# A change to a kernel

A Trainium2 kernel in Tile. Each change is traced through the code before it is run; then its result is given, and at the end why.

## The inputs

The reference program's inputs, by name, type and shape:

~~~text
x: float32 [128, 128, 512]
adj: bool [128, 128, 128]
L0_gnn_map_w: float32 [512, 512]
L0_gnn_map_b: float32 [512]
L0_gnn_q_w: float32 [512, 512]
L0_gnn_q_b: float32 [512]
L0_gnn_k_w: float32 [512, 512]
L0_gnn_k_b: float32 [512]
L0_gnn_gcn_map_w: float32 [512, 512]
L0_gnn_gcn_map_b: float32 [512]
L0_gnn_gcn_W: float32 [64, 64]
L1_gnn_Wq: float32 [512, 256]
L1_gnn_Wk: float32 [512, 256]
L1_gnn_Wv: float32 [512, 256]
L1_gnn_Wo: float32 [256, 512]
L1_gnn_bo: float32 [512]
~~~

## The kernel

This version passes the check below.

~~~python
from contextlib import ExitStack
import concourse.bass as bass
import concourse.tile as tile
from concourse import mybir
from concourse.masks import make_identity
from concourse._compat import with_exitstack
F32 = mybir.dt.float32
U8 = mybir.dt.uint8
AF = mybir.ActivationFunctionType
ALU = mybir.AluOpType
AX = mybir.AxisListType
PSUM = bass.MemoryType.PSUM
P = 128
NEG = -1.0e30
@with_exitstack
def kernel_body(
    ctx: ExitStack,
    tc: tile.TileContext,
    x: bass.AP,
    adj: bass.AP,
    map_w: bass.AP,
    map_wT: bass.AP,
    map_b: bass.AP,
    q_wT: bass.AP,
    q_b: bass.AP,
    k_wT: bass.AP,
    k_b: bass.AP,
    gcn_w: bass.AP,
    gcn_b: bass.AP,
    gcn_WT: bass.AP,
    wq: bass.AP,
    wk: bass.AP,
    wv: bass.AP,
    wo: bass.AP,
    bo: bass.AP,
    out: bass.AP,
):
    nc = tc.nc
    B, S, D = x.shape
    KC = D // P
    DK = 64
    H0 = D // DK
    PR = H0 // 2
    INNER = wq.shape[1]
    H1 = INNER // DK
    IC = INNER // P
    G = 2
    T = G * S
    NB = B // G
    SCALE = 1.0 / 8.0
    const = ctx.enter_context(tc.tile_pool(name="const", bufs=1))
    ps = ctx.enter_context(tc.tile_pool(name="ps", bufs=2, space=PSUM))
    ps2 = ctx.enter_context(tc.tile_pool(name="ps2", bufs=3, space=PSUM))
    def mm_bank(name):
        return ps.tile([P, 512], F32, tag="bank", name=name)
    ident = const.tile([P, P], F32, name="ident")
    make_identity(nc, ident)
    mhalf = const.tile([P, G * H0], F32, name="mhalf")
    nc.gpsimd.memset(mhalf, -0.5)
    w_map = const.tile([P, KC, D], F32, name="w_map")
    w_q = const.tile([P, KC, D], F32, name="w_q")
    w_k = const.tile([P, KC, D], F32, name="w_k")
    w_g = const.tile([P, KC, D], F32, name="w_g")
    w_q1 = const.tile([P, KC, INNER], F32, name="w_q1")
    w_k1 = const.tile([P, KC, INNER], F32, name="w_k1")
    w_v1 = const.tile([P, KC, INNER], F32, name="w_v1")
    w_o1 = const.tile([P, IC, D], F32, name="w_o1")
    b_m = const.tile([P, D], F32, name="b_m")
    b_g = const.tile([P, D], F32, name="b_g")
    b_o = const.tile([P, D], F32, name="b_o")
    b_q = const.tile([P, KC], F32, name="b_q")
    b_k = const.tile([P, KC], F32, name="b_k")
    nc.sync.dma_start(out=w_map, in_=map_wT.rearrange("(c p) o -> p c o", p=P))
    nc.sync.dma_start(out=b_m, in_=map_b[None, :].broadcast_to([P, D]))
    nc.scalar.dma_start(out=b_o, in_=bo[None, :].broadcast_to([P, D]))
    nc.scalar.dma_start(out=w_q1, in_=wq.rearrange("(c p) o -> p c o", p=P))
    nc.scalar.dma_start(out=w_k1, in_=wk.rearrange("(c p) o -> p c o", p=P))
    nc.scalar.dma_start(out=w_v1, in_=wv.rearrange("(c p) o -> p c o", p=P))
    nc.scalar.dma_start(out=w_o1, in_=wo.rearrange("(c p) o -> p c o", p=P))
    nc.vector.tensor_scalar_mul(w_q1, w_q1, SCALE)
    with tc.tile_pool(name="prep", bufs=1) as prep:
        mw = prep.tile([P, KC, D], F32, name="mw")
        nc.sync.dma_start(out=mw, in_=map_w.rearrange("(c p) i -> p c i", p=P))
        bm_col = prep.tile([P, KC], F32, name="bm_col")
        nc.sync.dma_start(out=bm_col, in_=map_b.rearrange("(c p) -> p c", p=P))
        for nm, srcT, bias, w_dst, b_dst, sc in (
            ("q", q_wT, q_b, w_q, b_q, SCALE),
            ("k", k_wT, k_b, w_k, b_k, 1.0),
        ):
            wT = prep.tile([P, KC, D], F32, name=f"wT_{nm}")
            nc.sync.dma_start(out=wT, in_=srcT.rearrange("(c p) o -> p c o", p=P))
            b_col = prep.tile([P, KC], F32, name=f"b_col_{nm}")
            nc.sync.dma_start(out=b_col, in_=bias.rearrange("(c p) -> p c", p=P))
            for ic in range(KC):
                pw = mm_bank(f"pw_{nm}_{ic}")
                for dc in range(KC):
                    nc.tensor.matmul(
                        pw,
                        lhsT=mw[:, dc, ic * P : (ic + 1) * P],
                        rhs=wT[:, dc, :],
                        start=(dc == 0),
                        stop=(dc == KC - 1),
                    )
                nc.scalar.mul(w_dst[:, ic, :], pw, sc)
            pb = mm_bank(f"pb_{nm}")
            for oc in range(KC):
                for dc in range(KC):
                    nc.tensor.matmul(
                        pb[:, oc : oc + 1],
                        lhsT=wT[:, dc, oc * P : (oc + 1) * P],
                        rhs=bm_col[:, dc : dc + 1],
                        start=(dc == 0),
                        stop=(dc == KC - 1),
                    )
            nc.vector.tensor_add(b_dst, pb[:, :KC], b_col)
            if sc != 1.0:
                nc.vector.tensor_scalar_mul(b_dst, b_dst, sc)
        gw = prep.tile([P, KC, D], F32, name="gw")
        nc.sync.dma_start(out=gw, in_=gcn_w.rearrange("(c p) i -> p c i", p=P))
        gb_col = prep.tile([P, KC], F32, name="gb_col")
        nc.sync.dma_start(out=gb_col, in_=gcn_b.rearrange("(c p) -> p c", p=P))
        bd = prep.tile([P, P], F32, name="bd")
        nc.vector.memset(bd, 0.0)
        for j in range(2):
            nc.sync.dma_start(out=bd[j * DK : (j + 1) * DK, j * DK : (j + 1) * DK], in_=gcn_WT)
        gb_wide = prep.tile([P, KC, P], F32, name="gb_wide")
        nc.vector.tensor_copy(gb_wide, gb_col[:, :, None].broadcast_to([P, KC, P]))
        for ic in range(KC + 1):
            pg = mm_bank(f"pg_{ic}")
            for c in range(KC):
                nc.tensor.matmul(
                    pg[:, c * P : (c + 1) * P],
                    lhsT=gw[:, c, ic * P : (ic + 1) * P] if ic < KC else gb_wide[:, c, :],
                    rhs=bd,
                    start=True,
                    stop=True,
                )
            nc.scalar.copy(w_g[:, ic, :] if ic < KC else b_g, pg)
    keep4 = ctx.enter_context(tc.tile_pool(name="keep4", bufs=4))
    keep3 = ctx.enter_context(tc.tile_pool(name="keep3", bufs=3))
    keep2 = ctx.enter_context(tc.tile_pool(name="keep2", bufs=2))
    work3 = ctx.enter_context(tc.tile_pool(name="work3", bufs=3))
    work2 = ctx.enter_context(tc.tile_pool(name="work2", bufs=2))
    small = ctx.enter_context(tc.tile_pool(name="small", bufs=6))
    W = DK + 2
    sems = []
    for i in range(2):
        t = const.tile([P, G, H0, W], F32, name=f"sem{i}")
        nc.vector.memset(t[:, :, :, DK:], 1.0)
        sems.append(t)
    def rsqrt(dst, src, n, floor, eps):
        op, by = (ALU.max, floor) if eps is None else (ALU.add, eps)
        nc.vector.tensor_scalar(dst, src, by, None, op)
        nc.gpsimd.tensor_tensor(dst, dst, mhalf[:, :n], ALU.pow)
    def normed(xg, nm):
        st = small.tile([P, nc.vector.BN_STATS_DIM], F32, tag="st", name=f"st_{nm}")
        nc.vector.bn_stats(st, xg)
        mv = small.tile([P, nc.vector.BN_AGGR_DIM], F32, tag="mv", name=f"mv_{nm}")
        nc.vector.bn_aggr(mv, st)
        rstd = small.tile([P, 1], F32, tag="rstd", name=f"rstd_{nm}")
        rsqrt(rstd, mv[:, 1:2], 1, None, 1e-5)
        hn = work3.tile([P, D], F32, tag="hn", name=f"hn_{nm}")
        nc.vector.tensor_scalar(hn, xg, mv[:, 0:1], rstd, ALU.subtract, ALU.mult)
        return hn
    def transposed(src, dst, relu, nm):
        pt = ps2.tile([P, G, KC, S], F32, tag="two", name=f"pt_{nm}")
        for g in range(G):
            for c in range(KC):
                nc.tensor.transpose(pt[:, g, c, :], src[g][:, c * P : (c + 1) * P], ident)
        if relu:
            nc.scalar.activation(dst, pt, AF.Relu)
        else:
            nc.scalar.copy(dst, pt)
    class Block:
        def __init__(self, b):
            self.b = b
            self.f = {}
        def cols(self, g):
            return slice(g * S, (g + 1) * S)
        def load(self):
            b = self.b
            self.xt = keep4.tile([P, G, D], F32, tag="xt", name=f"xt_{b}")
            nc.sync.dma_start(out=self.xt, in_=x[b * G : (b + 1) * G].rearrange("g s d -> s g d"))
            self.at = keep2.tile([P, G, S], U8, tag="at", name=f"at_{b}")
            nc.sync.dma_start(out=self.at, in_=adj[b * G : (b + 1) * G].rearrange("g s t -> s g t"))
        def masks(self):
            b = self.b
            self.neg1 = keep4.tile([P, G, S], F32, tag="neg1", name=f"neg1_{b}")
            nc.vector.tensor_scalar(self.neg1, self.at, 0.0, NEG, ALU.is_equal, ALU.mult)
            self.neg0 = keep2.tile([P, G, S], F32, tag="neg0", name=f"neg0_{b}")
            nc.vector.tensor_scalar(self.neg0, self.at, 0.0, NEG, ALU.not_equal, ALU.mult)
            self.free0 = keep2.tile([P, G], F32, tag="free0", name=f"free0_{b}")
            nc.vector.tensor_scalar(self.free0, self.at[:, :, 0], 0.0, None, ALU.is_equal)
        def norm0(self, g):
            self.f["hn0", g] = normed(self.xt[:, g, :], f"0_{self.b}_{g}")
        def h0(self):
            self.hT = keep2.tile([P, G, KC, S], F32, tag="hT", name=f"hT_{self.b}")
            transposed([self.f["hn0", g] for g in range(G)], self.hT, True, f"h0_{self.b}")
        def m(self, g):
            b = self.b
            pm = mm_bank(f"pm_{b}_{g}")
            for c in range(KC):
                nc.tensor.matmul(
                    pm,
                    lhsT=self.hT[:, g, c, :],
                    rhs=w_map[:, c, :],
                    start=(c == 0),
                    stop=(c == KC - 1),
                )
            m = work2.tile([P, D], F32, tag="m", name=f"m_{b}_{g}")
            nc.vector.tensor_add(m, pm, b_m)
            n = work3.tile([P, D], F32, tag="n", name=f"n_{b}_{g}")
            nc.scalar.activation(n, m, AF.Square)
            rn = small.tile([P, H0], F32, tag="rn", name=f"rn_{b}_{g}")
            nc.vector.tensor_reduce(rn, n.rearrange("p (h d) -> p h d", d=DK), AX.X, ALU.add)
            rsqrt(rn, rn, H0, 1e-16, None)
            nc.gpsimd.tensor_tensor(
                n.rearrange("p (h d) -> p h d", d=DK),
                m.rearrange("p (h d) -> p h d", d=DK),
                rn[:, :, None].broadcast_to([P, H0, DK]),
                ALU.mult,
            )
            self.f["n", g] = n
        def nT_of(self):
            self.nT = keep2.tile([P, G, PR, S], F32, tag="nT", name=f"nT_{self.b}")
            transposed([self.f["n", g] for g in range(G)], self.nT, False, f"n_{self.b}")
        def qk(self, nm, w, bias, half):
            if half == 0:
                self.f[nm] = keep2.tile([P, KC, T], F32, tag=nm, name=f"{nm}_{self.b}")
            pq = mm_bank(f"p{nm}_{self.b}_{half}").rearrange("p (c t) -> p c t", t=T)
            for j in range(2):
                oc = 2 * half + j
                for c in range(KC):
                    nc.tensor.matmul(
                        pq[:, j, :],
                        lhsT=w[:, c, oc * P : (oc + 1) * P],
                        rhs=self.hT[:, :, c, :],
                        start=(c == 0),
                        stop=(c == KC - 1),
                    )
            nc.vector.tensor_add(
                self.f[nm][:, 2 * half : 2 * half + 2, :],
                pq,
                bias[:, 2 * half : 2 * half + 2, None].broadcast_to([P, 2, T]),
            )
        def q0(self, half):
            self.qk("qT", w_q, b_q, half)
        def k0(self, half):
            self.qk("kT", w_k, b_k, half)
        def sem(self, g):
            pv = mm_bank(f"pv_{self.b}_{g}")
            for c in range(KC):
                nc.tensor.matmul(
                    pv,
                    lhsT=self.hT[:, g, c, :],
                    rhs=w_g[:, c, :],
                    start=(c == 0),
                    stop=(c == KC - 1),
                )
            nc.vector.tensor_add(
                sems[self.b % 2][:, g, :, :DK],
                pv.rearrange("p (h d) -> p h d", d=DK),
                b_g.rearrange("p (h d) -> p h d", d=DK),
            )
        def pairs(self, dst, lT, rT):
            for p in range(dst.shape[2]):
                for par in range(2):
                    rows = slice(par * DK, (par + 1) * DK)
                    nc.tensor.matmul(
                        dst[:, par, p, :], lhsT=lT(rows, p), rhs=rT(rows, p), start=True, stop=True
                    )
        def scores0(self, g):
            b, f, cols = self.b, self.f, self.cols(g)
            psc = ps2.tile([P, 2, PR, S], F32, tag="two", name=f"psc_{b}_{g}")
            self.pairs(psc, lambda r, p: f["qT"][r, p, cols], lambda r, p: f["kT"][r, p, cols])
            s = work3.tile([P, H0, S], F32, tag="s", name=f"s_{b}_{g}")
            nc.vector.tensor_add(
                s,
                psc.rearrange("p a c t -> p (a c) t"),
                self.neg0[:, g, None, :].broadcast_to([P, H0, S]),
            )
            mx = small.tile([P, H0], F32, tag="mx", name=f"mx_{b}_{g}")
            nc.vector.tensor_reduce(mx, s, AX.X, ALU.max, negate=True)
            z = small.tile([P, H0], F32, tag="z", name=f"z_{b}_{g}")
            f["s", g], f["mx", g], f["z", g] = s, mx, z
        def exps0(self, g, part):
            s, mx, z = (self.f[k, g] for k in ("s", "mx", "z"))
            for i in range(part * PR, (part + 1) * PR):
                h = 2 * (i % PR) + i // PR
                nc.scalar.activation(
                    s[:, i, :], s[:, i, :], AF.Exp, bias=mx[:, i : i + 1], accum_out=z[:, h : h + 1]
                )
        def near(self, g):
            b, f = self.b, self.f
            nT = self.nT
            pc = ps2.tile([P, 2, PR, S], F32, tag="two", name=f"pc_{b}_{g}")
            self.pairs(pc, lambda r, p: nT[r, g, p, :], lambda r, p: nT[r, g, p, :])
            s = f["s", g]
            nc.vector.scalar_tensor_tensor(
                s, pc.rearrange("p a c t -> p (a c) t"), 0.1, s, ALU.is_gt, ALU.mult
            )
        def near_T(self, g):
            pt = ps2.tile([P, H0, S], F32, tag="two", name=f"pt_{self.b}_{g}")
            for i in range(H0):
                nc.tensor.transpose(pt[:, i, :], self.f["s", g][:, i, :], ident)
            nearT = work2.tile([P, H0, S], F32, tag="nearT", name=f"nearT_{self.b}_{g}")
            nc.scalar.copy(nearT, pt)
            self.f["nearT", g] = nearT
        def mix0(self, g):
            b, f = self.b, self.f
            po = ps2.tile([P, H0, S], F32, tag="two", name=f"po_{b}_{g}")
            for h in range(H0):
                for half in range(2):
                    rows = slice(half * DK, (half + 1) * DK)
                    nc.tensor.matmul(
                        po[rows, h, :W],
                        lhsT=f["nearT", g][:, (h % 2) * PR + h // 2, rows],
                        rhs=sems[b % 2][:, g, h, :],
                        start=True,
                        stop=True,
                    )
            r = small.tile([P, H0], F32, tag="r", name=f"r_{b}_{g}")
            nc.vector.tensor_add(r, po[:, :, DK], f["z", g])
            nc.vector.reciprocal(r, r)
            if g == 0:
                self.x1 = keep2.tile([P, G, D], F32, tag="x1", name=f"x1_{b}")
            x1 = self.x1[:, g, :]
            nc.vector.scalar_tensor_tensor(
                x1.rearrange("p (h d) -> p h d", d=DK),
                po[:, :, :DK],
                self.free0[:, g : g + 1],
                r[:, :, None].broadcast_to([P, H0, DK]),
                ALU.mult,
                ALU.mult,
            )
            nc.vector.scalar_tensor_tensor(x1, x1, 0.0, self.xt[:, g, :], ALU.max, ALU.add)
            f["hn1", g] = normed(x1, f"1_{b}_{g}")
            nc.gpsimd.tensor_add(x1, x1, b_o)
        def h1(self):
            self.h1T = keep2.tile([P, G, KC, S], F32, tag="h1T", name=f"h1T_{self.b}")
            transposed([self.f["hn1", g] for g in range(G)], self.h1T, True, f"h1_{self.b}")
        def qk1(self, nm, w):
            pq = mm_bank(f"p{nm}_{self.b}").rearrange("p (c t) -> p c t", t=T)
            for oc in range(IC):
                for c in range(KC):
                    nc.tensor.matmul(
                        pq[:, oc, :],
                        lhsT=w[:, c, oc * P : (oc + 1) * P],
                        rhs=self.h1T[:, :, c, :],
                        start=(c == 0),
                        stop=(c == KC - 1),
                    )
            self.f[nm] = keep2.tile([P, IC, T], F32, tag=nm, name=f"{nm}_{self.b}")
            nc.scalar.copy(self.f[nm], pq)
        def q1(self):
            self.qk1("q1", w_q1)
        def k1(self):
            self.qk1("k1", w_k1)
        def v1(self):
            pv = mm_bank(f"pv1_{self.b}").rearrange("p (g o) -> p g o", g=G)
            for g in range(G):
                for c in range(KC):
                    nc.tensor.matmul(
                        pv[:, g, :],
                        lhsT=self.h1T[:, g, c, :],
                        rhs=w_v1[:, c, :],
                        start=(c == 0),
                        stop=(c == KC - 1),
                    )
            self.f["v1"] = keep2.tile([P, G, INNER], F32, tag="v1", name=f"v1_{self.b}")
            nc.scalar.copy(self.f["v1"], pv)
        def scores1(self):
            b, f = self.b, self.f
            pp = ps2.tile([P, 2, G, IC, S], F32, tag="two", name=f"ps1_{b}")
            for g in range(G):
                cols = self.cols(g)
                self.pairs(
                    pp[:, :, g, :, :],
                    lambda r, p: f["q1"][r, p, cols],
                    lambda r, p: f["k1"][r, p, cols],
                )
            s = work2.tile([P, 2, G, IC, S], F32, tag="s1", name=f"s1_{b}")
            for g in range(G):
                nc.vector.tensor_add(
                    s[:, :, g, :, :],
                    pp[:, :, g, :, :],
                    self.neg1[:, g, None, None, :].broadcast_to([P, 2, IC, S]),
                )
            mx = small.tile([P, 2, G, IC], F32, tag="mx1", name=f"mx1_{b}")
            nc.vector.tensor_reduce(mx, s, AX.X, ALU.max, negate=True)
            f["s1"], f["mx1"] = s, mx
            f["z1"] = small.tile([P, 2, G, IC], F32, tag="z1", name=f"z1_{b}")
        def exps1(self, g):
            s, mx, z = (self.f[k] for k in ("s1", "mx1", "z1"))
            for par in range(2):
                for c in range(IC):
                    nc.scalar.activation(
                        s[:, par, g, c, :],
                        s[:, par, g, c, :],
                        AF.Exp,
                        bias=mx[:, par, g, c : c + 1],
                        accum_out=z[:, par, g, c : c + 1],
                    )
        def weights1(self):
            s, z = self.f["s1"], self.f["z1"]
            nc.vector.reciprocal(z, z)
            for par in range(2):
                nc.gpsimd.tensor_tensor(
                    s[:, par],
                    s[:, par],
                    z[:, par, :, :, None].broadcast_to([P, G, IC, S]),
                    ALU.mult,
                )
        def attn_T(self):
            pt = ps2.tile([P, 2, G, IC, S], F32, tag="two", name=f"pt1_{self.b}")
            for par in range(2):
                for g in range(G):
                    for c in range(IC):
                        nc.tensor.transpose(
                            pt[:, par, g, c, :], self.f["s1"][:, par, g, c, :], ident
                        )
            aT = work2.tile([P, 2, G, IC, S], F32, tag="aT", name=f"aT_{self.b}")
            nc.scalar.copy(aT, pt)
            self.f["aT"] = aT
        def mix1(self):
            po = mm_bank(f"po1_{self.b}").rearrange("p (g c t) -> p g c t", g=G, t=S)
            for g in range(G):
                for h in range(H1):
                    par, c = h % 2, h // 2
                    nc.tensor.matmul(
                        po[par * DK : (par + 1) * DK, g, c, :],
                        lhsT=self.f["v1"][:, g, h * DK : (h + 1) * DK],
                        rhs=self.f["aT"][:, par, g, c, :],
                        start=True,
                        stop=True,
                    )
            oT = work2.tile([P, G, IC, S], F32, tag="oT", name=f"oT_{self.b}")
            nc.scalar.copy(oT, po)
            self.f["oT"] = oT
        def project(self, g):
            b = self.b
            py = mm_bank(f"py_{b}_{g}")
            for c in range(IC):
                nc.tensor.matmul(
                    py,
                    lhsT=self.f["oT"][:, g, c, :],
                    rhs=w_o1[:, c, :],
                    start=(c == 0),
                    stop=(c == IC - 1),
                )
            y = work2.tile([P, D], F32, tag="y", name=f"y_{b}_{g}")
            nc.vector.tensor_add(y, py, self.x1[:, g, :])
            nc.sync.dma_start(out=out[b * G + g], in_=y)
    TURN = (
        (-2, "load"),
        (0, "m", 0),
        (1, "scores0", 0),
        (1, "scores0", 1),
        (0, "m", 1),
        (1, "exps0", 0, 0),
        (2, "q1"),
        (1, "exps0", 0, 1),
        (2, "k1"),
        (1, "exps0", 1, 0),
        (2, "v1"),
        (1, "exps0", 1, 1),
        (1, "near", 0),
        (1, "near", 1),
        (2, "scores1"),
        (0, "q0", 0),
        (0, "nT_of"),
        (2, "exps1", 0),
        (0, "q0", 1),
        (1, "near_T", 0),
        (1, "near_T", 1),
        (2, "exps1", 1),
        (2, "weights1"),
        (0, "k0", 0),
        (-1, "masks"),
        (-1, "norm0", 0),
        (0, "k0", 1),
        (2, "attn_T"),
        (-1, "norm0", 1),
        (0, "sem", 0),
        (1, "mix0", 0),
        (1, "mix0", 1),
        (2, "mix1"),
        (0, "sem", 1),
        (-1, "h0"),
        (2, "project", 0),
        (2, "project", 1),
        (1, "h1"),
    )
    blocks = {}
    def block(b):
        if b not in blocks:
            blocks[b] = Block(b)
        return blocks[b]
    for b in range(2):
        block(b).load()
    block(0).masks()
    for g in range(G):
        block(0).norm0(g)
    block(0).h0()
    for turn in range(NB + 2):
        for back, step, *args in TURN:
            b = turn - back
            if 0 <= b < NB:
                getattr(block(b), step)(*args)
        blocks.pop(turn - 2, None)
def kernel(**inputs):
    import numpy as np
    import concourse.bacc as bacc
    from concourse.bass_utils import run_bass_kernel_spmd
    def l0(name):
        return np.asarray(inputs["L0_gnn_" + name])
    def l1(name):
        return np.asarray(inputs["L1_gnn_" + name])
    given = {
        "x": np.asarray(inputs["x"]),
        "adj": np.asarray(inputs["adj"]),
        "map_w": l0("map_w"),
        "map_wT": l0("map_w").T,
        "map_b": l0("map_b"),
        "q_wT": l0("q_w").T,
        "q_b": l0("q_b"),
        "k_wT": l0("k_w").T,
        "k_b": l0("k_b"),
        "gcn_w": l0("gcn_map_w"),
        "gcn_b": l0("gcn_map_b"),
        "gcn_WT": l0("gcn_W").T,
        "wq": l1("Wq"),
        "wk": l1("Wk"),
        "wv": l1("Wv"),
        "wo": l1("Wo"),
        "bo": l1("bo"),
    }
    nc = bacc.Bacc("TRN2", target_bir_lowering=False, num_devices=1)
    arrays, args = {}, []
    for name, a in given.items():
        a = np.ascontiguousarray(a)
        arrays[f"in_{name}"] = a
        args.append(
            nc.dram_tensor(f"in_{name}", a.shape, mybir.dt.from_np(a.dtype), kind="ExternalInput").ap()
        )
    args.append(nc.dram_tensor("out_0", given["x"].shape, F32, kind="ExternalOutput").ap())
    with tile.TileContext(nc) as tc:
        kernel_body(tc, *args)
    r = run_bass_kernel_spmd(nc, [arrays], core_ids=[0])
    return r.results[0]["out_0"]
~~~

## The check

Each version is built for the chip and then run in the instruction-level simulator with its race detector on. The run must end, and the outputs must be finite and agree with the reference within bounds. A version can fail by a data race, a semaphore race, a deadlock, NaN or inf, wrong values, a read of memory that it has not written, or a refusal by the build. The simulator fills memory that was never written with NaN and refuses most reads of bytes that still belong to an earlier tile. Tile gives a tile its slot at its first write; tiles of one tag take their slots in the order in which the code first writes them, while other ready work may be reordered; a deadlock over slots is found when the kernel is built. The race detector takes semaphore waits and drains, with what follows from them, as order. Queue order serves between TensorE's matmuls and transposes, except in the row-tile case below; on another engine it does not order a compute instruction's write after an earlier compute instruction's read, whatever the distance. It also counts as data races, when nothing orders them, two engines on one PSUM bank and 32-partition quadrant, reads included; two matmuls from different row tiles of one tiling mode into one bank and quadrant; and two Pool instructions in which different Q7 cores both read or both write the same 16 partitions, the cores being counted from each operand's start partition. A wait on an engine's compute instruction covers its earlier compute instructions. Most reads of SBUF or PSUM bytes last written under another tensor's name are refused, padding included.

## Change 1, to the kernel above

~~~diff
--- before.py
+++ after.py
@@ -148,29 +148,25 @@
         t = const.tile([P, G, H0, W], F32, name=f"sem{i}")
         nc.vector.memset(t[:, :, :, DK:], 1.0)
         sems.append(t)
-    def rsqrt(dst, src, n, floor, eps):
-        op, by = (ALU.max, floor) if eps is None else (ALU.add, eps)
-        nc.vector.tensor_scalar(dst, src, by, None, op)
-        nc.gpsimd.tensor_tensor(dst, dst, mhalf[:, :n], ALU.pow)
-    def normed(xg, nm):
+    def stats(xg, nm):
         st = small.tile([P, nc.vector.BN_STATS_DIM], F32, tag="st", name=f"st_{nm}")
         nc.vector.bn_stats(st, xg)
         mv = small.tile([P, nc.vector.BN_AGGR_DIM], F32, tag="mv", name=f"mv_{nm}")
         nc.vector.bn_aggr(mv, st)
         rstd = small.tile([P, 1], F32, tag="rstd", name=f"rstd_{nm}")
-        rsqrt(rstd, mv[:, 1:2], 1, None, 1e-5)
+        nc.vector.tensor_scalar(rstd, mv[:, 1:2], 1e-5, None, ALU.add)
+        nc.gpsimd.tensor_tensor(rstd, rstd, mhalf[:, :1], ALU.pow)
+        return mv, rstd
+    def normed(xg, mv, rstd, nm):
         hn = work3.tile([P, D], F32, tag="hn", name=f"hn_{nm}")
         nc.vector.tensor_scalar(hn, xg, mv[:, 0:1], rstd, ALU.subtract, ALU.mult)
         return hn
-    def transposed(src, dst, relu, nm):
+    def transposed(src, nm):
         pt = ps2.tile([P, G, KC, S], F32, tag="two", name=f"pt_{nm}")
         for g in range(G):
             for c in range(KC):
                 nc.tensor.transpose(pt[:, g, c, :], src[g][:, c * P : (c + 1) * P], ident)
-        if relu:
-            nc.scalar.activation(dst, pt, AF.Relu)
-        else:
-            nc.scalar.copy(dst, pt)
+        return pt
     class Block:
         def __init__(self, b):
             self.b = b
@@ -185,17 +181,21 @@
             nc.sync.dma_start(out=self.at, in_=adj[b * G : (b + 1) * G].rearrange("g s t -> s g t"))
         def masks(self):
             b = self.b
+            self.neg0 = keep2.tile([P, G, S], F32, tag="neg0", name=f"neg0_{b}")
+            nc.gpsimd.tensor_scalar(self.neg0, self.at, 0.0, NEG, ALU.is_gt, ALU.mult)
             self.neg1 = keep4.tile([P, G, S], F32, tag="neg1", name=f"neg1_{b}")
-            nc.vector.tensor_scalar(self.neg1, self.at, 0.0, NEG, ALU.is_equal, ALU.mult)
-            self.neg0 = keep2.tile([P, G, S], F32, tag="neg0", name=f"neg0_{b}")
-            nc.vector.tensor_scalar(self.neg0, self.at, 0.0, NEG, ALU.not_equal, ALU.mult)
-            self.free0 = keep2.tile([P, G], F32, tag="free0", name=f"free0_{b}")
-            nc.vector.tensor_scalar(self.free0, self.at[:, :, 0], 0.0, None, ALU.is_equal)
+            nc.gpsimd.tensor_scalar(self.neg1, self.at, 0.0, NEG, ALU.is_equal, ALU.mult)
+            self.free0 = keep3.tile([P, G], F32, tag="free0", name=f"free0_{b}")
+            nc.gpsimd.tensor_scalar(self.free0, self.at[:, :, 0], 0.0, None, ALU.is_equal)
+        def stats0(self, g):
+            self.f["st0", g] = stats(self.xt[:, g, :], f"0_{self.b}_{g}")
         def norm0(self, g):
-            self.f["hn0", g] = normed(self.xt[:, g, :], f"0_{self.b}_{g}")
+            self.f["hn0", g] = normed(self.xt[:, g, :], *self.f["st0", g], f"0_{self.b}_{g}")
         def h0(self):
+            self.f["ph0"] = transposed([self.f["hn0", g] for g in range(G)], f"h0_{self.b}")
+        def h0_out(self):
             self.hT = keep2.tile([P, G, KC, S], F32, tag="hT", name=f"hT_{self.b}")
-            transposed([self.f["hn0", g] for g in range(G)], self.hT, True, f"h0_{self.b}")
+            nc.scalar.activation(self.hT, self.f["ph0"], AF.Relu)
         def m(self, g):
             b = self.b
             pm = mm_bank(f"pm_{b}_{g}")
@@ -207,26 +207,33 @@
                     start=(c == 0),
                     stop=(c == KC - 1),
                 )
-            m = work2.tile([P, D], F32, tag="m", name=f"m_{b}_{g}")
-            nc.vector.tensor_add(m, pm, b_m)
-            n = work3.tile([P, D], F32, tag="n", name=f"n_{b}_{g}")
-            nc.scalar.activation(n, m, AF.Square)
-            rn = small.tile([P, H0], F32, tag="rn", name=f"rn_{b}_{g}")
-            nc.vector.tensor_reduce(rn, n.rearrange("p (h d) -> p h d", d=DK), AX.X, ALU.add)
-            rsqrt(rn, rn, H0, 1e-16, None)
+            self.f["pm", g] = pm
+        def m_out(self, g):
+            m = work2.tile([P, D], F32, tag="m", name=f"m_{self.b}_{g}")
+            nc.vector.tensor_add(m, self.f["pm", g], b_m)
+            self.f["m", g] = m
+        def squares(self, g):
+            n = work3.tile([P, D], F32, tag="n", name=f"n_{self.b}_{g}")
+            nc.scalar.activation(n, self.f["m", g], AF.Square)
+            self.f["n", g] = n
+        def norms(self, g):
+            n = self.f["n", g].rearrange("p (h d) -> p h d", d=DK)
+            rn = small.tile([P, H0], F32, tag="rn", name=f"rn_{self.b}_{g}")
+            nc.vector.tensor_reduce(rn, n, AX.X, ALU.add)
+            nc.vector.tensor_scalar(rn, rn, 1e-16, None, ALU.max)
+            nc.gpsimd.tensor_tensor(rn, rn, mhalf[:, :H0], ALU.pow)
             nc.gpsimd.tensor_tensor(
-                n.rearrange("p (h d) -> p h d", d=DK),
-                m.rearrange("p (h d) -> p h d", d=DK),
+                n,
+                self.f["m", g].rearrange("p (h d) -> p h d", d=DK),
                 rn[:, :, None].broadcast_to([P, H0, DK]),
                 ALU.mult,
             )
-            self.f["n", g] = n
         def nT_of(self):
+            self.f["pn"] = transposed([self.f["n", g] for g in range(G)], f"n_{self.b}")
+        def nT_out(self):
             self.nT = keep2.tile([P, G, PR, S], F32, tag="nT", name=f"nT_{self.b}")
-            transposed([self.f["n", g] for g in range(G)], self.nT, False, f"n_{self.b}")
-        def qk(self, nm, w, bias, half):
-            if half == 0:
-                self.f[nm] = keep2.tile([P, KC, T], F32, tag=nm, name=f"{nm}_{self.b}")
+            nc.scalar.copy(self.nT, self.f["pn"])
+        def qk(self, nm, w, half):
             pq = mm_bank(f"p{nm}_{self.b}_{half}").rearrange("p (c t) -> p c t", t=T)
             for j in range(2):
                 oc = 2 * half + j
@@ -238,15 +245,24 @@
                         start=(c == 0),
                         stop=(c == KC - 1),
                     )
+            self.f["p", nm, half] = pq
+        def qk_out(self, nm, bias, half):
+            if half == 0:
+                self.f[nm] = keep2.tile([P, KC, T], F32, tag=nm, name=f"{nm}_{self.b}")
+            pq = self.f["p", nm, half]
             nc.vector.tensor_add(
                 self.f[nm][:, 2 * half : 2 * half + 2, :],
                 pq,
                 bias[:, 2 * half : 2 * half + 2, None].broadcast_to([P, 2, T]),
             )
         def q0(self, half):
-            self.qk("qT", w_q, b_q, half)
+            self.qk("qT", w_q, half)
+        def q0_out(self, half):
+            self.qk_out("qT", b_q, half)
         def k0(self, half):
-            self.qk("kT", w_k, b_k, half)
+            self.qk("kT", w_k, half)
+        def k0_out(self, half):
+            self.qk_out("kT", b_k, half)
         def sem(self, g):
             pv = mm_bank(f"pv_{self.b}_{g}")
             for c in range(KC):
@@ -257,6 +273,9 @@
                     start=(c == 0),
                     stop=(c == KC - 1),
                 )
+            self.f["pv", g] = pv
+        def sem_out(self, g):
+            pv = self.f["pv", g]
             nc.vector.tensor_add(
                 sems[self.b % 2][:, g, :, :DK],
                 pv.rearrange("p (h d) -> p h d", d=DK),
@@ -273,16 +292,23 @@
             b, f, cols = self.b, self.f, self.cols(g)
             psc = ps2.tile([P, 2, PR, S], F32, tag="two", name=f"psc_{b}_{g}")
             self.pairs(psc, lambda r, p: f["qT"][r, p, cols], lambda r, p: f["kT"][r, p, cols])
+            f["psc", g] = psc
+        def scores0_out(self, g):
+            b, f = self.b, self.f
+            psc = f["psc", g]
             s = work3.tile([P, H0, S], F32, tag="s", name=f"s_{b}_{g}")
             nc.vector.tensor_add(
                 s,
                 psc.rearrange("p a c t -> p (a c) t"),
                 self.neg0[:, g, None, :].broadcast_to([P, H0, S]),
             )
+            f["s", g] = s
+        def max0(self, g):
+            b, f = self.b, self.f
             mx = small.tile([P, H0], F32, tag="mx", name=f"mx_{b}_{g}")
-            nc.vector.tensor_reduce(mx, s, AX.X, ALU.max, negate=True)
+            nc.vector.tensor_reduce(mx, f["s", g], AX.X, ALU.max, negate=True)
             z = small.tile([P, H0], F32, tag="z", name=f"z_{b}_{g}")
-            f["s", g], f["mx", g], f["z", g] = s, mx, z
+            f["mx", g], f["z", g] = mx, z
         def exps0(self, g, part):
             s, mx, z = (self.f[k, g] for k in ("s", "mx", "z"))
             for i in range(part * PR, (part + 1) * PR):
@@ -295,7 +321,9 @@
             nT = self.nT
             pc = ps2.tile([P, 2, PR, S], F32, tag="two", name=f"pc_{b}_{g}")
             self.pairs(pc, lambda r, p: nT[r, g, p, :], lambda r, p: nT[r, g, p, :])
-            s = f["s", g]
+            f["pc", g] = pc
+        def near_out(self, g):
+            s, pc = self.f["s", g], self.f["pc", g]
             nc.vector.scalar_tensor_tensor(
                 s, pc.rearrange("p a c t -> p (a c) t"), 0.1, s, ALU.is_gt, ALU.mult
             )
@@ -303,8 +331,10 @@
             pt = ps2.tile([P, H0, S], F32, tag="two", name=f"pt_{self.b}_{g}")
             for i in range(H0):
                 nc.tensor.transpose(pt[:, i, :], self.f["s", g][:, i, :], ident)
+            self.f["pnear", g] = pt
+        def near_T_out(self, g):
             nearT = work2.tile([P, H0, S], F32, tag="nearT", name=f"nearT_{self.b}_{g}")
-            nc.scalar.copy(nearT, pt)
+            nc.scalar.copy(nearT, self.f["pnear", g])
             self.f["nearT", g] = nearT
         def mix0(self, g):
             b, f = self.b, self.f
@@ -319,6 +349,10 @@
                         start=True,
                         stop=True,
                     )
+            f["po", g] = po
+        def mix0_out(self, g):
+            b, f = self.b, self.f
+            po = f["po", g]
             r = small.tile([P, H0], F32, tag="r", name=f"r_{b}_{g}")
             nc.vector.tensor_add(r, po[:, :, DK], f["z", g])
             nc.vector.reciprocal(r, r)
@@ -334,11 +368,17 @@
                 ALU.mult,
             )
             nc.vector.scalar_tensor_tensor(x1, x1, 0.0, self.xt[:, g, :], ALU.max, ALU.add)
-            f["hn1", g] = normed(x1, f"1_{b}_{g}")
+        def stats1(self, g):
+            self.f["st1", g] = stats(self.x1[:, g, :], f"1_{self.b}_{g}")
+        def norm1(self, g):
+            x1 = self.x1[:, g, :]
+            self.f["hn1", g] = normed(x1, *self.f["st1", g], f"1_{self.b}_{g}")
             nc.gpsimd.tensor_add(x1, x1, b_o)
         def h1(self):
+            self.f["ph1"] = transposed([self.f["hn1", g] for g in range(G)], f"h1_{self.b}")
+        def h1_out(self):
             self.h1T = keep2.tile([P, G, KC, S], F32, tag="h1T", name=f"h1T_{self.b}")
-            transposed([self.f["hn1", g] for g in range(G)], self.h1T, True, f"h1_{self.b}")
+            nc.scalar.activation(self.h1T, self.f["ph1"], AF.Relu)
         def qk1(self, nm, w):
             pq = mm_bank(f"p{nm}_{self.b}").rearrange("p (c t) -> p c t", t=T)
             for oc in range(IC):
@@ -350,8 +390,10 @@
                         start=(c == 0),
                         stop=(c == KC - 1),
                     )
+            self.f["p", nm] = pq
+        def qk1_out(self, nm):
             self.f[nm] = keep2.tile([P, IC, T], F32, tag=nm, name=f"{nm}_{self.b}")
-            nc.scalar.copy(self.f[nm], pq)
+            nc.vector.tensor_copy(self.f[nm], self.f["p", nm])
         def q1(self):
             self.qk1("q1", w_q1)
         def k1(self):
@@ -367,8 +409,10 @@
                         start=(c == 0),
                         stop=(c == KC - 1),
                     )
+            self.f["pv1"] = pv
+        def v1_out(self):
             self.f["v1"] = keep2.tile([P, G, INNER], F32, tag="v1", name=f"v1_{self.b}")
-            nc.scalar.copy(self.f["v1"], pv)
+            nc.vector.tensor_copy(self.f["v1"], self.f["pv1"])
         def scores1(self):
             b, f = self.b, self.f
             pp = ps2.tile([P, 2, G, IC, S], F32, tag="two", name=f"ps1_{b}")
@@ -379,6 +423,10 @@
                     lambda r, p: f["q1"][r, p, cols],
                     lambda r, p: f["k1"][r, p, cols],
                 )
+            f["ps1"] = pp
+        def scores1_out(self):
+            b, f = self.b, self.f
+            pp = f["ps1"]
             s = work2.tile([P, 2, G, IC, S], F32, tag="s1", name=f"s1_{b}")
             for g in range(G):
                 nc.vector.tensor_add(
@@ -419,8 +467,10 @@
                         nc.tensor.transpose(
                             pt[:, par, g, c, :], self.f["s1"][:, par, g, c, :], ident
                         )
+            self.f["pa"] = pt
+        def attn_T_out(self):
             aT = work2.tile([P, 2, G, IC, S], F32, tag="aT", name=f"aT_{self.b}")
-            nc.scalar.copy(aT, pt)
+            nc.scalar.copy(aT, self.f["pa"])
             self.f["aT"] = aT
         def mix1(self):
             po = mm_bank(f"po1_{self.b}").rearrange("p (g c t) -> p g c t", g=G, t=S)
@@ -434,8 +484,10 @@
                         start=True,
                         stop=True,
                     )
+            self.f["po1"] = po
+        def mix1_out(self):
             oT = work2.tile([P, G, IC, S], F32, tag="oT", name=f"oT_{self.b}")
-            nc.scalar.copy(oT, po)
+            nc.scalar.copy(oT, self.f["po1"])
             self.f["oT"] = oT
         def project(self, g):
             b = self.b
@@ -448,48 +500,90 @@
                     start=(c == 0),
                     stop=(c == IC - 1),
                 )
+            self.f["py", g] = py
+        def project_out(self, g):
+            b = self.b
             y = work2.tile([P, D], F32, tag="y", name=f"y_{b}_{g}")
-            nc.vector.tensor_add(y, py, self.x1[:, g, :])
+            nc.vector.tensor_add(y, self.f["py", g], self.x1[:, g, :])
             nc.sync.dma_start(out=out[b * G + g], in_=y)
     TURN = (
         (-2, "load"),
         (0, "m", 0),
+        (2, "h1"),
+        (0, "m_out", 0),
+        (0, "squares", 0),
+        (2, "h1_out"),
         (1, "scores0", 0),
         (1, "scores0", 1),
         (0, "m", 1),
+        (1, "scores0_out", 0),
+        (1, "scores0_out", 1),
+        (1, "max0", 0),
+        (0, "norms", 0),
         (1, "exps0", 0, 0),
+        (1, "max0", 1),
         (2, "q1"),
+        (0, "m_out", 1),
+        (0, "squares", 1),
         (1, "exps0", 0, 1),
+        (0, "norms", 1),
         (2, "k1"),
+        (2, "qk1_out", "q1"),
         (1, "exps0", 1, 0),
         (2, "v1"),
+        (2, "qk1_out", "k1"),
         (1, "exps0", 1, 1),
+        (-1, "masks"),
         (1, "near", 0),
         (1, "near", 1),
         (2, "scores1"),
+        (2, "v1_out"),
+        (1, "near_out", 0),
+        (1, "near_out", 1),
         (0, "q0", 0),
+        (2, "scores1_out"),
         (0, "nT_of"),
+        (0, "q0_out", 0),
         (2, "exps1", 0),
+        (0, "nT_out"),
+        (2, "exps1", 1),
+        (2, "weights1"),
         (0, "q0", 1),
         (1, "near_T", 0),
         (1, "near_T", 1),
-        (2, "exps1", 1),
-        (2, "weights1"),
+        (0, "q0_out", 1),
+        (1, "near_T_out", 0),
+        (1, "near_T_out", 1),
+        (-1, "stats0", 0),
+        (-1, "stats0", 1),
         (0, "k0", 0),
-        (-1, "masks"),
+        (2, "attn_T"),
+        (0, "k0_out", 0),
+        (2, "attn_T_out"),
+        (0, "k0", 1),
         (-1, "norm0", 0),
-        (0, "k0", 1),
-        (2, "attn_T"),
         (-1, "norm0", 1),
         (0, "sem", 0),
+        (0, "k0_out", 1),
         (1, "mix0", 0),
         (1, "mix0", 1),
         (2, "mix1"),
+        (0, "sem_out", 0),
+        (2, "mix1_out"),
+        (1, "mix0_out", 0),
+        (1, "mix0_out", 1),
         (0, "sem", 1),
         (-1, "h0"),
+        (0, "sem_out", 1),
+        (-1, "h0_out"),
         (2, "project", 0),
+        (1, "stats1", 0),
+        (1, "stats1", 1),
+        (2, "project_out", 0),
         (2, "project", 1),
-        (1, "h1"),
+        (1, "norm1", 0),
+        (2, "project_out", 1),
+        (1, "norm1", 1),
     )
     blocks = {}
     def block(b):
@@ -500,14 +594,17 @@
         block(b).load()
     block(0).masks()
     for g in range(G):
+        block(0).stats0(g)
         block(0).norm0(g)
     block(0).h0()
-    for turn in range(NB + 2):
-        for back, step, *args in TURN:
-            b = turn - back
-            if 0 <= b < NB:
-                getattr(block(b), step)(*args)
-        blocks.pop(turn - 2, None)
+    block(0).h0_out()
+    with tc.manual_schedule():
+        for turn in range(NB + 2):
+            for back, step, *args in TURN:
+                b = turn - back
+                if 0 <= b < NB:
+                    getattr(block(b), step)(*args)
+            blocks.pop(turn - 2, None)
 def kernel(**inputs):
     import numpy as np
     import concourse.bacc as bacc
~~~

### Trace

1. The hunks in order.
 - `rsqrt` and `normed` become `stats` and `normed`. Tags st, mv, rstd and hn are unchanged.
 - `transposed` returns its "two" PSUM tile, and the copy out moves to `h0_out`, `nT_out` and `h1_out`.
 - `masks` moves from vector to gpsimd, `not_equal` becomes `is_gt`, and free0 moves from keep2 to keep3.
 - `m` splits into `m`, `m_out`, `squares` and `norms`.
 - `qk`, `sem`, `scores0`, `near`, `near_T`, `mix0`, `qk1`, `v1`, `scores1`, `attn_T`, `mix1` and `project` each split into a PE part and an `_out` part; `scores0` also gives up its max reduce to `max0`.
 - The q1, k1 and v1 copies move from scalar to vector.
 - `stats1` and `norm1` leave `mix0`.
 - TURN is rewritten, with `h1` moved to back 2.
 - The prologue gains `stats0` and `h0_out`, and the loop sits in `tc.manual_schedule()`.

2. Shapes. w_g is filled from a 512-column bank, so D=512, KC=4, H0=8, PR=4. S=128, T=256. The `pq` and `pv` views of one bank give INNER=256 and IC=2. "bank" has 2 slots of one bank and "two" has 3 slots of two banks, 8 in all, unchanged.

3. Does written order ever need a third "bank" slot? In a middle turn:
 - m0 is taken and freed by `m_out 0`. m1 and q1 are both live, then `m_out 1` frees m1 before k1.
 - `qk1_out q1` precedes v1. `qk1_out k1` and `v1_out` precede `q0 0`.
 - q0 0, q0 1 and k0 0 are each freed before the next is taken.
 - k0 1 and sem 0 are live, and `k0_out 1` precedes `mix1`. sem 0 and mix1 are live, and `sem_out 0` and `mix1_out` precede `sem 1`.
 - `sem_out 1` precedes project 0, and `project_out 0` precedes project 1, whose out precedes the next turn.

 The peak is 2, so each new first write waits only on a reader written earlier.

4. The same for "two". h1 is freed by `h1_out`. scores0 0 and 1 are freed by their outs. near 0, near 1 and scores1 fill three slots. `near_out 0`, `near_out 1` and `scores1_out` all come before `nT_of`. `nT_out` precedes `near_T` 0 and 1, and their outs precede `attn_T`. `attn_T_out` precedes mix0 0 and 1, and their outs precede `h0`, with `h0_out` after. The peak is 3.

5. SBUF tags that live across turns, at turn t.
 - xt: load takes t+2 while t+1, t and t-1 live. Block t-2 was last read by `mix0_out` at t-1. Four slots suffice.
 - at: t+2 replaces t, whose masks ran at t-1. At turn 0, block 2 replaces block 0, masked in the prologue.
 - neg1: `masks` (t+1) precedes `scores1_out` (t-2), so t+1, t, t-1 and t-2 are live, exactly 4.
 - neg0: `scores0_out` (t-1) precedes `masks`, leaving t and t+1, exactly 2.
 - free0: `mix0_out` (t-1) follows `masks`, so three blocks live; keep3 has 3 slots.
 - x1: t-1 is first written while t-2 awaits `project_out`. Two slots hold them, since t-3 ended a turn earlier.

6. The other tags.
 - hT: `h0_out` writes t+1 beside t. qT, kT and nT are written at t and read at t+1, two slots each.
 - hn: the pair from `norm1` is read by `h1` at the start of the next turn, before `norm0` takes two more. Those are read by `h0` before the next `norm1`. The peak is 2 of 3.
 - n, m, s, nearT, s1, aT, oT and y turn over inside a turn, apart from the output DMA of y.
 - Each stats tag takes four tiles a turn against six slots. z is first written by `exps0` and read by `mix0_out` in the same turn.

7. First and last turns. At turn 0 only backs 0, -1 and -2 run, and block 0 has hT from the prologue's `h0_out`. At turn 1, `scores0` of block 0 finds qT and kT. At turn 2, `h1` of block 0 reads `hn1` set by `norm1` at turn 1. At turn NB+1, block NB-1 runs back 2 only, and the pop comes after all its steps.

8. Does any split lose a name or order? `scores1_out` binds `pp = f["ps1"]` and still makes mx1 and z1 before `exps1`. Keys ("p", nm) and ("p", nm, half) differ. In `norms`, `n` is a view, while `f["n", g]` stays the tile that `nT_of` slices. `stats1` follows both `mix0_out` steps. `norm1` reads x1 before adding b_o to it, and `project_out` reads that sum a turn later. Thus bo is added once and stays outside the normalisation.

9. sems. `sem_out` of t writes `sems[t % 2]`, while `mix0` of t-1 reads the other tile. `mix0` of t-2 read the first one a turn earlier, and Tile records that write-after-read. Columns DK onward keep the 1.0 memset.

10. Is the moved mask work legal and equal? at is uint8 in SBUF, so `is_gt` 0 matches `not_equal` 0, and the fp32 products are unchanged. No operand is in PSUM, as the Trainium skill (GPSIMD Engine Reference) demands of Pool. All operands start at partition 0, so each Q7 core keeps its own 16 partitions. The skill does not list the compare operations Pool accepts, a small residue of doubt. The vector copies of q1, k1 and v1 are fp32 PSUM to SBUF, which that engine may do.

11. PSUM collisions. The skill's PSUM page forbids two engines on one bank and quadrant, reads included. Each tile has PE as writer and one reading engine. `po` has vector alone, and "two" tiles have scalar or vector. Slot reuse by PE waits on the release, which depends on all accessors. In `pairs`, row tiles 0 and 64 write `dst[:, par, p, :]`; the par stride is 512 fp32, one full bank, for both psc and ps1. Row tiles therefore stay in separate banks. mix0 and mix1 use column tiles on different partitions.

12. Space, in bytes per partition with small tiles rounded to 32.
 - const: 512+64+32768+12288+4096+6144+64+8448 = 64384.
 - keep4: 16384+4096 = 20480.
 - keep2: 512+2048+49152+12288 = 64000. keep3: 96.
 - work3: 24576. work2: 36864. small: 9·32·6 = 1728.

 The sum is 212128 against about 212,800. The growth is 32 bytes, and it fits by about 700.

13. Cross-queue cycles under fixed order. Every wait found in steps 3 to 6 points to an instruction earlier in the written sequence, so in-order queues cannot form a cycle. On the sync queue, load of t+2 waits on `mix0_out` of turn t-1 and precedes the output DMAs of turn t. The body of `manual_schedule` is not printed. Taken as fixing order only, with semaphores still generated, it breaks nothing above.

14. Weighing. No fault was found. The tightest new access is the write of neg1 for block t+1 ahead of `scores1_out` of t-2, closed by keep4's four slots; free0 is closed likewise by `keep3.tile`. The remaining doubts are the Pool compare on uint8 and the unseen scheduler context. The forecast is that the version passes.

Verdict before the run: it passes the check (chance of passing: 84 in 100).

### Result

The version passed the check. It also gave the right result on a Trainium2 chip.

## Why change 1 passed

A near version deadlocked:

~~~text
DeadlockException: Deadlock detected!
Tile xt_4_715 (needed by I-716, InstDMACopy from kernel.py::179) is waiting for a slot of tag 'xt' of pool 'keep4' (bufs=4); all of that tag's slots are held by xt_0_255, xt_1_259, xt_2_300, xt_3_432.
Tile free0_2_512 (needed by I-513, InstTensorScalarPtr from kernel.py::189) is waiting for a slot of tag 'free0' of pool 'keep2' (bufs=2); all of that tag's slots are held by free0_0_267, free0_1_336.
Tile pv_1_1_678 (needed by I-679, InstMatmult from kernel.py::269) is waiting for a slot of tag 'bank' of pool 'ps' (bufs=2); all of that tag's slots are held by pkT_1_1_613, pv_1_0_626.
[cut]
~~~

From that version to this one:

~~~diff
--- before.py
+++ after.py
@@ -186,5 +186,5 @@
             self.neg1 = keep4.tile([P, G, S], F32, tag="neg1", name=f"neg1_{b}")
             nc.gpsimd.tensor_scalar(self.neg1, self.at, 0.0, NEG, ALU.is_equal, ALU.mult)
-            self.free0 = keep2.tile([P, G], F32, tag="free0", name=f"free0_{b}")
+            self.free0 = keep3.tile([P, G], F32, tag="free0", name=f"free0_{b}")
             nc.gpsimd.tensor_scalar(self.free0, self.at[:, :, 0], 0.0, None, ALU.is_equal)
         def stats0(self, g):
~~~

The riskiest place is `free0`. In turn t, `(-1, "masks")` writes it for block t+1 before `(1, "mix0_out", 0)` and `(1, "mix0_out", 1)` read it for block t-1. Blocks t-1, t and t+1 are then live together. `self.free0 = keep3.tile(...)` gives three slots, so the new write replaces block t-2, whose readers ran a turn earlier.

The near version differs only in `keep2`. Its message says free0_2_512 (needed by I-513) waits while free0_0_267 and free0_1_336 hold both slots. By the code, in turn 1 free0_0 is freed only after `mix0_out` of block 0. The likely rest of the cycle is that `tc.manual_schedule()` holds written order. Pool then stops at I-513, the later Pool `pow` of `stats0` does not run, and `norm0` on vector waits for it. `k0_out 1`, `sem_out 0` and `mix0_out` stand behind `norm0`. The pv_1_1_678 wait, with pkT_1_1_613 and pv_1_0_626 held, fits this, as does xt_4_715 waiting while xt_0_255 is held.

The first kernel also had `free0` in `keep2` with `masks` before `mix0`. What likely protected it is the absence of `manual_schedule`, since other ready work could be reordered ahead. The deciding rule, slots held until the last reader, comes from the message and the code.

The trace in hindsight. Step 5 decided it: "free0: `mix0_out` (t-1) follows `masks`, so three blocks live; keep3 has 3 slots." Step 13 drew the consequence, that slot waits point to earlier instructions. Recounted, the peaks are 2 for "bank" and 3 for "two", and SBUF comes to 212128 of about 212,800 bytes, leaving about 700.



Step 13 rested on the unprinted body of `manual_schedule`, "Taken as fixing order only, with semaphores still generated". The pass shows that this version is ordered well enough, and the near deadlock fits fixed order. Step 10's open doubt, Pool compares on uint8, is settled by the build and by the separate chip run.

To carry over. When a change puts a software-pipelined loop under a fixed schedule, count for each tag the tiles live between the written place of the first write and that of the last read, and check that `bufs` reaches that count. A slot that the scheduler could wait for by reordering may deadlock once the order is fixed.
